# A change to a kernel

A Trainium2 kernel in raw Bass. Each change is traced through the code before it is run; then its result is given, and at the end why.

## The inputs

The reference program's inputs, by name, type and shape:

~~~text
x: float32 [8, 256, 256]
cond_64: float32 [8, 64]
fside_16xSxS_0: float32 [16, 256, 256]
mask_BxS_bk0: bool [8, 256]
L0_cond_wt: float32 [8, 256]
L0_cond_wg: float32 [8, 64]
L0_cond_w_gate: float32 [8, 256, 128]
L0_cond_w_up: float32 [8, 256, 128]
L0_cond_w_down: float32 [8, 128, 256]
L0_cond_sw_gate: float32 [256, 256]
L0_cond_sw_up: float32 [256, 256]
L0_cond_sw_down: float32 [256, 256]
L0_ffn_Wg: float32 [256, 8]
L0_ffn_bg: float32 [8]
L0_ffn_W1: float32 [8, 256, 512]
L0_ffn_b1: float32 [8, 512]
L0_ffn_W2: float32 [8, 512, 256]
L0_ffn_b2: float32 [8, 256]
L1_cond_g_in: float32 [256]
L1_cond_null_attn_bias: float32 [16]
L1_cond_Wq: float32 [256, 1024]
L1_cond_Wkv: float32 [256, 128]
L1_cond_Wo: float32 [1024, 256]
L1_cond_g_out: float32 [256]
L1_ffn_gate_w: float32 [16, 256]
L1_ffn_expert_bias: float32 [16]
L1_ffn_w1: float32 [16, 128, 256]
L1_ffn_b1: float32 [16, 128]
L1_ffn_w2: float32 [16, 256, 128]
L1_ffn_b2: float32 [16, 256]
L1_ffn_w3: float32 [16, 128, 256]
L1_ffn_b3: float32 [16, 128]
L1_ffn_sw1: float32 [256, 256]
L1_ffn_sb1: float32 [256]
L1_ffn_sw2: float32 [256, 256]
L1_ffn_sb2: float32 [256]
L1_ffn_sw3: float32 [256, 256]
L1_ffn_sb3: float32 [256]
~~~

## The kernel

This version passes the check below. Parts that the changes do not touch are left out, as marked.

~~~python
from contextlib import ExitStack
import concourse.bass as bass
from concourse import mybir
F32 = mybir.dt.float32
F16 = mybir.dt.float16
I32 = mybir.dt.int32
U32 = mybir.dt.uint32
U8 = mybir.dt.uint8
ALU = mybir.AluOpType
ACT = mybir.ActivationFunctionType
AX_X = mybir.AxisListType.X
P = 128
BATCH, SEQ, DIM = 8, 256, 256
# ... lines 14 to 16 left out
PAIRS = 2 * TOKENS
# ... lines 18 to 22 left out
HEADS, DH = 16, 64
# ... lines 24 to 33 left out
NPAIR = HEADS // 2
# ... lines 35 to 65 left out
class Ring:
    def __init__(self, sem, name, depth=RING, part_of=None):
        self.sems = part_of.sems[:depth] if part_of else [sem(f"{name}{r}") for r in range(depth)]
        self.count = part_of.count if part_of else [0] * depth
class RingOf(Ring):
    def __init__(self, *parts):
        self.sems = [s for ring, a, z in parts for s in ring.sems[a:z]]
        self.count = [n for ring, a, z in parts for n in ring.count[a:z]]
class Again(Ring):
    def __init__(self, *parts):
        self.sems, self.count = [s for s, n in parts], [n for s, n in parts]
class Use:
    def __init__(self, ring, tiles, dmas=1):
        self.sems, self.dmas = ring.sems, dmas
        self.before = list(ring.count)
        depth = len(ring.sems)
        for r in range(depth):
            ring.count[r] += 16 * dmas * len(range(r, tiles, depth))
        self.after = list(ring.count)
# ... lines 85 to 143 left out
class Attention:
    def __init__(self, sem, loads):
# ... lines 146 to 174 left out
        self.blocks_stored = None
        self.blocks_loaded = None
# ... lines 177 to 183 left out
def build(nc, io):
    ctx = ExitStack()
    with ctx:
# ... lines 187 to 213 left out
        c_wo = c_wo.rearrange("p (j n) -> p j n", j=NPAIR)
# ... lines 215 to 352 left out
        ffn_y = [b[:, 0:DIM] for b in (psY, psM)]
        rows_x = psX[:, :].rearrange("p (k i n) -> p k i n", k=KD, i=QT)
        keys_values_x = psX[:, 0:SEQ]
        values_x = psX[:, SEQ:SEQ + QT * DH].rearrange("p (i n) -> p i n", i=QT)
        y0_dram = nc.dram_tensor("y0_scratch", [TOKENS, DIM], F32, kind="Internal").ap()
        d_in = nc.dram_tensor("d_rows", [16 * TOKENS, ZROW], F32, kind="Internal").ap()
        blocks_dram = nc.dram_tensor("c_blocks", [4, 4, P, PIECE], F32, kind="Internal").ap()
        def by_tile(dram):
            return dram.rearrange("(t p) d -> t p d", p=P)
        def dram_tile(dram, t):
            return by_tile(dram)[bass.ds(t, 1), :, :].rearrange("o p d -> (o p) d")
        consts_made = sem("consts_made")
        first_loaded = sem("first_loaded")
        consts_loaded = sem("consts_loaded")
        x_loaded = sem("x_loaded")
        logitsT_done, logitsT_ready = sem("logitsT_done"), sem("logitsT_ready")
        def done_dmas(use, s0, off):
            each, depth = 16 * use.dmas, len(use.sems)
            return (each // depth) * s0 + each * (off // depth + 1) + use.before[off % depth]
        def wait_dma(eng, use, s0, off):
            eng.wait_ge(use.sems[off % len(use.sems)], done_dmas(use, s0, off))
        def wait_slot_free(eng, use, s0, off):
            wait(eng, use.sems[off % RING], done_dmas(use, s0, off) - 16 * use.dmas)
        def wait_dmas(eng, use):
            for s, n in zip(use.sems, use.after):
                eng.wait_ge(s, n)
        slots_stored, results_moved, tokens_stored = (Ring(sem, n) for n in ("slots_stored", "results_moved", "tokens_stored"))
        rows_gathered_deep = Ring(sem, "rows_gathered", ROWS_DEEP)
        rows_gathered = Ring(sem, "rows_gathered", ROWS, part_of=rows_gathered_deep)
        w1_loaded = Ring(sem, "w1_loaded")
        x_chunk = Use(slots_stored, RING)
        def slot_rows(f, off):
            ring = d_rows if f.name == "df" else rows
            return ring[:, off % len(f.loaded.sems), 0:DIM]
        def rows_landed(f, s0, off):
            return f.loaded.sems[off % len(f.loaded.sems)], done_dmas(f.loaded, s0, off)
        def stage(name, experts, src, loads, eps):
            s = Stage(sem, name, experts, src, 16 * loads, eps)
            s.pair_dram = nc.dram_tensor(f"{name}_pairs", [PAIRS + s.NT * P, DIM], F32, kind="Internal").ap() if name != "a" else None
            s.slot_dram = nc.dram_tensor(f"{name}_slots", [s.NT * P, DIM], F32, kind="Internal").ap() if name == "a" else None
            s.slots_stored = {"a": lambda: Use(slots_stored, (s.NT + 1) // PAIR), "b": lambda: Use(results_moved, s.NT), "d": lambda: None}[name]()
            s.gathered = Use(results_moved, TT, dmas=2) if name == "a" else None
            s.all_routed = 3 if name == "b" else 2
            s.experts = (s.routed, 1) if name == "d" else (s.experts_known, 4)
            s.token_stored = Use(tokens_stored, TT) if name == "b" else None
            return s
        def ffn(name, n, hw, hk, kind, st, w_in, w_out, b_in, b_out):
            f = Ffn(sem, name, n, hw, hk, kind, st, w_in, w_out, b_in, b_out)
            f.loaded = Use(rows_gathered_deep if kind == "leaky" else rows_gathered, n) if kind != "silu" else None
            f.outs = n if kind == "gelu" else (n + 1) // PAIR
            f.h_read = f.h_pre if kind == "gelu" else f.h_ready
            return f
        A = stage("a", 8, io["x"], 4, 1e-20)
        B = stage("b", 8, y0_dram, 3, 1e-9)
        D = stage("d", 16, None, 20, 1e-10)
        fA = ffn("af", A.NT, 256, 1, "leaky", st=A,
                 w_in=lambda j, k, t: a_wr[:, t % (DEEP * PAIR), k * 2 * P + j * P:k * 2 * P + (j + 1) * P],
                 w_out=lambda j, e: one(a_down, e), b_in=None, b_out=None)
        fB = ffn("bf", B.NT, 512, 4, "gelu", st=B,
                 w_in=lambda j, k, r: b_w1[:, r, (k * 4 + j) * P:(k * 4 + j + 1) * P],
                 w_out=lambda j, e: b_w2[:, bass.ds(e, 1), j, :].rearrange("p o n -> p (o n)"),
                 b_in=lambda e: one(b_b1, e).unsqueeze(2).to_broadcast([P, 4, P]), b_out=lambda e: one(b_b2, e))
        fD = ffn("df", D.NT, 256, 1, "silu", st=D,
                 w_in=lambda j, k, t: d_wr[:, t % (DEEP * PAIR), k * 2 * P + j * P:k * 2 * P + (j + 1) * P],
                 w_out=lambda j, e: one(d_w2, e), b_in=lambda j, e: d_b13[:, j, bass.ds(e, 1)], b_out=lambda e: one(d_b2, e))
        a_xT = a_xT.rearrange("p (k t) -> p k t", k=KD)
        def a_x_of(k, q):
            return a_xT[:, k, q * QUAD * P:(q + 1) * QUAD * P]
        def d_x_of(k, q):
            both = acc[:, QUAD * q:QUAD * q + QUAD, :].rearrange("p t n -> p (t n)")
            return both.rearrange("p (b k n) -> p b k n", b=QUAD // QT, k=KD)[:, :, k, :]
        A.rt, B.rt = rt_a, rt_b
        A.shared = Shared(sem, "as", A.tokT_ready, QUAD, a_x_of, a_hT.rearrange("p (r c t) -> p r c t", r=2, c=CHUNKS),
                          a_parts.rearrange("p (r n t) -> p r n t", r=KEPT, n=2), a_sgu, a_sdown, None)
        B.shared = None
        D.shared = Shared(sem, "ds", D.tokT_ready, QUAD // QT, d_x_of, None, d_parts, d_s13, d_s2, d_sb13)
        B.token_ready, D.token_ready = A.combined, sem("d_token_ready")
        D.dispatched = Use(RingOf((rows_gathered_deep, ROWS, ROWS_DEEP)), 4 * BATCH)
        A.ffn, B.ffn, D.ffn = fA, fB, fD
        fA.tiles, fD.tiles = (lambda f: lambda p: range(PAIR * p, min(PAIR * p + PAIR, f.n)))(fA), (lambda f: lambda p: range(PAIR * p, min(PAIR * p + PAIR, f.n)))(fD)
        fA.w_ring, fA.w_of = a_wr, lambda e: a_gu[:, bass.ds(e, 1), :, :].rearrange("p o k n -> p (o k n)")
        fD.w_ring, fD.w_of = d_wr, lambda e: d_w13[:, bass.ds(e, 1), :, :].rearrange("p o k n -> p (o k n)")
        fB.w1 = Use(w1_loaded, fB.n)
        rows_loaded = RingOf((w1_loaded, 0, RING), (slots_stored, 0, RING))
        fD.loaded = Use(rows_loaded, fD.n)
        D.slots_stored = Use(rows_gathered, fD.n)
        class Experts:
            def __init__(self, eng, f, depth=RING):
                self.eng, self.f, self.depth = eng, f, depth
                self.registers = [eng.alloc_register(f"{f.name}_expert{r}") for r in range(depth)]
            def fetch(self, s0, o):
                if live(s0, o, self.f.n):
                    self.eng.reg_load(self.registers[o % self.depth], tile_expert[0:1, bass.ds(s0 + o, 1)])
            def of(self, o):
                return self.eng.snap(self.registers[o % self.depth], min_val=0, max_val=self.f.st.E - 1)
        def logits_of(st, a, z):
            bank, at = (psL, 0) if a < HALF else (psM, HALF)
            return bank[:, (a - at) * st.E:(z - at) * st.E]
        def pe_turn_tokens(pe, st, rows, t, banks, u):
            wait(pe, st.tokT_ready, t - len(banks) + 1)
            for k in range(KD):
                last = pe.transpose(banks[u % len(banks)][:, k, :], rows[:, k * P:(k + 1) * P], ident[:, :])
            last.then_inc(st.tok_turned, 1)
        def pe_warm(pe):
            pe.wait_ge(consts_made, 2)
            for _ in range(8):
                pe.matmul(psM[:, 0:P], ones_f[:, :], ones_f[:, :], start=True, stop=True)
        def pe_cond_logits(pe):
            pe.wait_ge(cond_step, 1)
            pe.matmul(psM[:, 0:64], ones_f[0:64, :], cg[:, :, :].rearrange("p b e -> p (b e)"), start=True, stop=True
                      ).then_inc(cond_step, 1)
        def pe_router_quads(pe, st, w):
            def turn_back(q):
                pe.wait_ge(logitsT_ready, q + 1)
                for t in range(QUAD * q, QUAD * q + QUAD):
                    at = (t % QUAD) * P
                    pe.transpose(logits_of(st, t, t + 1), logitsT[0:st.E, q % 2, at:at + P], ident[0:st.E, 0:st.E]
                                 ).then_inc(st.logits_done, 1)
            def direct(q):
                for t in range(QUAD * q, QUAD * q + QUAD):
                    pe.wait_ge(st.tokT_ready, t + 1)
                    for k in range(KD):
                        last = pe.matmul(logits_of(st, t, t + 1), a_xT[:, k, t * P:(t + 1) * P], w[:, k, :],
                                         start=(k == 0), stop=(k == KD - 1))
                    last.then_inc(st.logits_done, 1)
            quads = TT // QUAD
            for q in range(quads + 1):
                if q < quads:
                    pe.wait_ge(x_chunk.sems[q], 16)
                for t in range(QUAD * q, min(QUAD * q + QUAD, TT)):
                    pe_turn_tokens(pe, st, acc[:, t, :], t, quad_x, t)
                if q == 1:
                    pe.wait_ge(first_loaded, 16 * len(first))
                    pe_cond_logits(pe)
                if 1 <= q < quads:
                    pe.wait_ge(st.tokT_ready, QUAD * q)
                    for k in range(KD):
                        last = pe.matmul(psH[0:st.E, (q - 1) % 2, :], w[:, k, :],
                                         st.shared.x_of(k, q - 1), start=(k == 0), stop=(k == KD - 1))
                    last.then_inc(logitsT_done, 1)
                if q == quads:
                    pe.wait_ge(cond_step, 3)
                if q >= 2:
                    turn_back(q - 2)
                if q == quads:
                    direct(q - 1)
        def pe_router_turn(pe, st, t):
            pe.wait_ge(st.token_ready, t + 1)
            pe_turn_tokens(pe, st, xr[:, t % RING, :], t, router_x, t)
        def pe_router_logits(pe, st, w, t):
            pe.wait_ge(st.tokT_ready, t + 1)
            for k in range(KD):
                last = pe.matmul(logits_of(st, t, t + 1), xrT[:, t % 2, k, :], w[:, k, :],
                                 start=(k == 0), stop=(k == KD - 1))
            last.then_inc(st.logits_done, 1)
        def pe_keep_clock(pe, n):
            for _ in range(n):
                pe.transpose(psY[:, 0:P], ident[:, :], ident[:, :])
        def pe_counts(pe, st):
            n = TT * st.E
            pe.wait_ge(st.onehot_ready, 2)
            oh_et = oh16[:, 0:n].rearrange("p (t e) -> p e t", e=st.E)
            pe.matmul(psM[:, 0:n], before16[:, :], oh_et, start=True, stop=True)
            pe.matmul(psM[:, n:2 * n], ones16[:, :], oh_et, start=True, stop=True).then_inc(st.prefix_done, 1)
        def pe_expert_row(pe, st):
            pe.wait_ge(st.experts_known, 2)
# ... lines 519 to 650 left out
        def act_shared_rest_d(act, sh):
            act.wait_ge(D.routed, D.all_routed)
            act.wait_ge(sh.h_ready, UNITS)
            wait_dmas(act, D.slots_stored)
# ... lines 655 to 849 left out
        def ask_w1(eng, experts, f, s0, o):
            experts.fetch(s0, o)
            e = experts.of(o)
            eng.dma_start(b_w1[:, o % RING, :], io["b_w1"][bass.ds(e, 1), :, :].rearrange("o p n -> (o p) n")
                          ).then_inc(f.w1.sems[o % RING], 16)
# ... lines 855 to 882 left out
        def dve_ffn_b(dve, f):
            experts = Experts(dve, f)
            def body(s0, u):
# ... lines 886 to 892 left out
                if live(s0, u - 2, f.n):
# ... lines 894 to 896 left out
                    wait_slot_free(dve, f.st.slots_stored, s0, u - 2)
# ... lines 898 to 901 left out
        def dve_ffn_pairs(dve, f):
# ... lines 903 to 918 left out
            def results(p):
                n, stored = len(f.tiles(p)), f.st.slots_stored
# ... lines 921 to 1128 left out
                if st is B and t >= ROWS:
                    pool.wait_ge(f.turned, t - ROWS + 1)
                elif st is A and t >= ROWS_DEEP:
                    pool.wait_ge(f.turned, (t - ROWS_DEEP) // PAIR + 1)
                landed, _ = rows_landed(f, 0, t)
                pool.indirect_dma_start(out=slot_rows(f, t), out_offset=None, in_=st.src,
                                        in_offset=bass.IndirectOffsetOnAxis(ap=inv[:, t:t + 1], axis=0)).then_inc(landed, 16)
        def pool_scatter_rows(pool, st, t):
            if t == 0:
                pool.wait_ge(st.routed, 2)
            pool.wait_ge(st.ffn.y_out, t + 1)
            pool.indirect_dma_start(out=st.pair_dram, out_offset=bass.IndirectOffsetOnAxis(ap=home[:, t:t + 1], axis=0),
                                    in_=ys[:, t % RING, :], in_offset=None).then_inc(st.slots_stored.sems[t % RING], 16)
        def pool_scatter_results(pool, st):
            f = st.ffn
            for t in range(st.NT):
                if t % PAIR == 0:
                    pool.wait_ge(f.y_out, t // PAIR + 1)
                    pool.wait_ge(st.homed, 2 * (t // PAIR) + 2)
                pool.indirect_dma_start(out=st.pair_dram, out_offset=bass.IndirectOffsetOnAxis(ap=home[:, t:t + 1], axis=0),
                                        in_=d_ys[:, t % ROWS, :], in_offset=None).then_inc(st.slots_stored.sems[t % ROWS], 16)
        def sp_load_rows(sp, st):
            f = st.ffn
            sp.wait_ge(*st.experts)
            wait_dmas(sp, st.dispatched)
            at = [sp.alloc_register(f"{f.name}_start{r}") for r in range(RING)]
            for t in range(f.n):
                if t >= ROWS:
                    p = (t - ROWS) // PAIR
                    sp.wait_ge(f.turned, p + 1)
                    sp.wait_ge(st.homed, 2 * p + 2)
                sp.reg_load(at[t % RING], tile_start[0:1, t:t + 1])
                row = sp.snap(at[t % RING], min_val=0, max_val=16 * TOKENS - P)
                sp.dma_start(d_rows[:, t % ROWS, :], d_in[bass.ds(row, P), :]).then_inc(f.loaded.sems[t % ROWS], 16)
        def load_results(eng, st, tiles):
            for t in tiles:
                if t < TT - SUMMED:
                    eng.dma_start(pair_rows_d[:, t, :, :], pair_rows(st, t)).then_inc(st.gathered.sems[t], 16)
                else:
                    own = t - (TT - SUMMED)
                    eng.dma_start(sum_rows[:, own, :, :], pair_rows(st, t)).then_inc(st.summed.sems[own], 16)
        def sp_combine(sp, st):
            wait_dmas(sp, st.slots_stored)
            load_results(sp, st, range(0, TT - SUMMED))
            for t in range(TT):
                sp.wait_ge(st.combined, t + 1)
                sp.dma_start(dram_tile(io["out"], t), x2[:, t, :]).then_inc(out_stored.sems[t % RING], 16)
            wait_dmas(sp, out_stored)
        def pool_slots(pool, st, between=None):
            behind = ROWS + 3
            for t in range(ROWS, st.NT + behind):
                if t >= behind:
                    pool_scatter_rows(pool, st, t - behind)
                if t < st.NT:
                    pool_gather_rows(pool, st, t, t + 1)
                if between is not None:
                    between(pool, t)
        def pool_gather_results(pool, st):
            pool.wait_ge(st.routed, st.all_routed)
            wait_dmas(pool, st.slots_stored)
            for t in range(TT):
                if t >= RING:
                    pool.wait_ge(st.combined, t - RING + 1)
                for c in range(2):
                    pool.indirect_dma_start(out=gat[:, t % RING, c, :], out_offset=None, in_=st.slot_dram,
                                            in_offset=bass.IndirectOffsetOnAxis(ap=slot_u[:, c * TT + t:c * TT + t + 1], axis=0)
                                            ).then_inc(st.gathered.sems[t % RING], 16)
        def pair_rows(st, t):
            pairs = st.pair_dram[0:PAIRS, :].rearrange("(t p c) d -> t p c d" if st is D else "(c t p) d -> t p c d", c=2, p=P)
            return pairs[bass.ds(t, 1), :, :, :].rearrange("o p c d -> (o p) c d")
        def sp_store_slots(sp, st):
            f, tiles = st.ffn, by_tile(st.slot_dram).rearrange("t p d -> p t d")
            for p in range(f.outs):
                n, at = len(f.tiles(p)), PAIR * (p % 2)
                sp.wait_ge(f.y_out, p + 1)
                sp.dma_start(tiles[:, PAIR * p:PAIR * p + n, :], ys[:, at:at + n, :]).then_inc(st.slots_stored.sems[p % RING], 16)
        def sp_store_tokens(sp, st, store):
            def body(s0, u):
                sp.wait_ge(st.combined, s0 + u + 1)
                store(s0, u)
            steps(sp, TT, body, 0, 0)
        C = Attention(sem, 16 * 5)
        first_pair = Use(tokens_stored, 1)
        C.blocks_stored = Use(RingOf((tokens_stored, 0, 2)), NPAIR * BATCH)
        C.blocks_loaded = Use(RingOf((tokens_stored, 2, 4)), NPAIR * BATCH)
        tokens_stored.count = C.blocks_stored.after + C.blocks_loaded.after
        def pe_null(pe):
            pe.wait_ge(C.kT_fixed, 2)
            for j in range(NPAIR):
                last = pe.matmul(psM[:, 0:DIM], nv2[:, 0:1].to_broadcast([P, P]), c_wo[:, j, :], start=(j == 0), stop=(j == NPAIR - 1))
            last.then_inc(C.null_mm, 1)
        def pe_queries(pe, k, j, odd, b):
            if j == 0:
                pe.wait_ge(C.xnT_ready, 2 * b + 2)
            wait(pe, C.qr_ready, k if k < 2 else k - k % 2)
            for c in range(KD):
                last = pe.matmul(psY[:, (k % 2) * SEQ:(k % 2 + 1) * SEQ], c_wq[:, c, j * P:(j + 1) * P], c_xnT[:, odd, c, :],
                                 start=(c == 0), stop=(c == KD - 1))
            last.then_inc(C.qr_mm, 1)
        def pe_scores(pe, p, j, b):
            pe.wait_ge(C.qr_ready, p + 1)
            if j == 0:
                pe.wait_ge(C.kvT_ready, 3 * b + 2)
            wait(pe, C.score_ready, 2 * (p - 1))
            for i, (a, z) in enumerate(((0, KEYS0), (KEYS0, KEYS))):
                for o in range(2):
                    half = slice(DH * o, DH * o + DH)
                    last = pe.matmul(psS[j % 2][:, o, a:z], c_qr[half, j % 2, i * P:(i + 1) * P], c_kT[half, i:i + z - a],
                                     start=True, stop=True)
            last.then_inc(C.s_mm, 1)
        def pe_sum(pe, p, j, b):
            wait_dma(pe, C.blocks_loaded, 0, p)
            if j == 0:
                pe.wait_ge(C.v_ready, b + 1)
            wait(pe, C.o_ready, p - p % 2)
            sums = psL[:, :].rearrange("p (i r a q) -> p i r a q", i=QT, r=2, q=32)[:, :, p % 2, :, :]
            weights = c_x2[p % 4][:, :, 0:2 * (QT + 1), :].rearrange("p a (o i) q -> p o i a q", o=2)
            for n, queries, blocks in ((0, slice(0, QT), slice(0, QT)), (1, slice(1, QT), slice(QT, QT + 1))):
                for o in range(2):
                    last = pe.matmul(sums[DH * o:DH * o + DH, queries, :, :],
                                     c_v[:, b % 2, n, :], weights[:, o, blocks, :, :], start=(n == 0), stop=(n == 1))
            last.then_inc(C.pv_mm, 1)
        def pe_out(pe, p, j, b):
            pe.wait_ge(C.o_ready, p + 1)
            if j == 0:
                wait(pe, C.out_raw, 2 * b)
            for i in range(QT):
                last = pe.matmul(psM[:, i * DIM:(i + 1) * DIM], c_oT[:, i, p % 2, :], c_wo[:, j, :],
                                 start=(j == 0 and i == 0), stop=(j == NPAIR - 1), skip_group_check=True)
            last.then_inc(C.wo_mm, 1)
        def pe_rows(pe, b):
            pe.wait_ge(C.xn_ready, 2 * b + 2)
            wait(pe, C.v_ready, b)
            if b >= 3:
                pe.wait_ge(D.tokT_ready, b - 2)
            for i in range(QT):
                for k in range(KD):
                    last = pe.transpose(rows_x[:, k, i, :], c_xn[:, i, k * P:(k + 1) * P], ident[:, :])
            last.then_inc(C.xn_turned, 1)
        def pe_kv(pe, b, odd):
            pe.wait_ge(C.xnT_ready, 2 * b + 2)
            for k in range(KD):
                last = pe.matmul(keys_values_x, c_wkv[:, k, :], c_xnT[:, odd, k, :],
                                 start=(k == 0), stop=(k == KD - 1))
            last.then_inc(C.kv_mm, 1)
        def pe_v_turn(pe, b):
            pe.wait_ge(C.kvT_ready, 3 * b + 3)
            for i in range(QT):
                last = pe.transpose(values_x[:, i, :], c_vT[DH:P, i * P:(i + 1) * P], ident[DH:P, DH:P])
            last.then_inc(C.v_turned, 1)
        def pe_z_turn(pe, b):
            if b == BATCH - 1:
                pe.wait_ge(D.psx_read, 2 * b - 1)
            elif b == BATCH - 2:
                pe.wait_ge(D.tokT_ready, b)
            else:
                pe.wait_ge(C.v_ready, b + 3)
            pe.wait_ge(D.token_ready, 4 * b + 2)
            for i in range(QT):
                for k in range(KD):
                    last = pe.transpose(rows_x[:, k, i, :], d_stage[:, b % 2, 0, i, k * P:(k + 1) * P], ident[:, :])
            last.then_inc(D.tok_turned, 1)
        def pe_z_logits(pe, b, bank):
            pe.wait_ge(D.tokT_ready, b + 1)
            zT = acc[:, QT * b:QT * b + QT, :].rearrange("p i n -> p (i n)").rearrange("p (k i n) -> p k i n", k=KD, i=QT)
            for i in range(QT):
                for k in range(KD):
                    last = pe.matmul(bank[:, 16 * i:16 * i + 16], zT[:, k, i, :], d_gw[:, k, :], start=(k == 0), stop=(k == KD - 1))
            last.then_inc(D.logits_done, 1)
# ... lines 1298 to 1340 left out
        def pe_batch(pe, b, odd, first, last):
            pairs = NPAIR * BATCH
            for k in range(NPAIR // 2):
                a = NPAIR * b + 2 * k
                x = a - LAG
                for p in (a + 2, a + 3):
                    if p < pairs:
                        pe_scores(pe, p, p % NPAIR, p // NPAIR)
                for s in (x, x + 1):
                    if s >= 0:
                        pe_sum(pe, s, s % NPAIR, s // NPAIR)
# ... lines 1352 to 1359 left out
                for p in (a + 4, a + 5):
                    if p < pairs:
                        pe_queries(pe, p, p % NPAIR, p // NPAIR % 2, p // NPAIR)
                if k == 2 and last:
                    pe.wait_ge(D.weights_loaded, D.loads)
                    pe.wait_ge(C.qr_ready, pairs)
# ... lines 1366 to 1368 left out
                for s in (x, x + 1):
                    if s >= 0:
                        pe_out(pe, s, s % NPAIR, s // NPAIR)
# ... lines 1372 to 1386 left out
        def pe_attention(pe):
# ... lines 1388 to 1399 left out
            first = NPAIR * (BATCH - 1)
            for j in range(NPAIR - LAG, NPAIR, 2):
                for i in (j, j + 1):
                    pe_sum(pe, first + i, i, BATCH - 1)
                if j == NPAIR - LAG:
# ... lines 1405 to 1455 left out
        def act_load_d(act, p):
            n = p - NPAIR - 12
# ... lines 1458 to 1481 left out
        def act_batch(act, b, odd, first, last):
            for j in range(NPAIR):
                p = 8 * b + j
                more = not (last and j == NPAIR - 1)
                if first and j == 5:
                    act_rowsT(act, b + 1, 1 - odd)
                if j % 2 == 0 and p + 2 < NPAIR * BATCH:
# ... lines 1489 to 1530 left out
        def dve_first_batch(dve):
            for i, landed in enumerate((first_pair.sems[0], C.pairs_loaded)):
                row = x2[:, i, :]
                dve.wait_ge(landed, first_pair.after[0] if i == 0 else 16)
# ... lines 1535 to 1574 left out
        def dve_blocks(dve, p, j, o):
            n = ORDER.index(o)
            dve.wait_ge(C.p_ready, 4 * p + 2 * n + 2)
            if p >= 4 and n == 0:
                wait_dma(dve, C.blocks_stored, 0, p - 4)
            nc.vector.transpose(out=c_x1[p % 4][:, :, (QT + 1) * o:(QT + 1) * (o + 1), :].rearrange("p b i q -> p i b q"),
                                in_=c_p[:, j % 2, o, 1:1 + BLOCK].rearrange("p (i b q) -> p i b q", b=4, q=32)).then_inc(C.blocks_turned, 1)
        def dve_o(dve, p):
            dve.wait_ge(C.pv_mm, p + 2)
            wait_dma(dve, C.blocks_loaded, 0, p)
            wait_dma(dve, C.blocks_loaded, 0, p + 1)
# ... lines 1586 to 1747 left out
        def dve_batch(dve, b, odd, first, last):
            for j in range(NPAIR):
                p = 8 * b + j
                more = not (last and j == NPAIR - 1)
# ... lines 1752 to 1777 left out
        def dve_attention(dve):
# ... lines 1779 to 1795 left out
            for j in range(NPAIR - LAG - 2, NPAIR, 2):
                dve_o(dve, NPAIR * (BATCH - 1) + j)
# ... lines 1798 to 1881 left out
        def pool_dispatch(pool, b, n):
# ... lines 1883 to 1888 left out
            pool.indirect_dma_start(out=d_in, out_offset=bass.IndirectOffsetOnAxis(ap=t_dest[:, b % 2, n:n + 1], axis=0),
                                    in_=d_stage[:, b % 2, c, i, :], in_offset=None).then_inc(D.dispatched.sems[n], 16)
        def pool_batch(pool, b, odd, first, last):
            for j in range(NPAIR):
                p = 8 * b + j
                over = (j + 2) // NPAIR
                for n, o in enumerate(ORDER):
                    early = j == 6 and b + 2 < BATCH
                    h = 2 * j + n - 12 if early else 2 * j + n if first else 2 * j + n + 2
                    due = early or (h <= 2 * QT and not last)
                    if due:
                        pool_pairs_wait(pool, b + 2 if early else b + 1, h)
                    if j == 4 and n == 0:
                        pool.wait_ge(C.xn_ready, 2 * b + 2)
                    if not (last and over):
                        pool_bm(pool, b + over, p + 2, (j + 2) % NPAIR, o)
                    if due:
                        pool_pairs(pool, b + 2 if early else b + 1, h)
                    if (j, n) == ((3, 0) if first else (2, 1)) and not last:
                        pool_row_rstd(pool, b + 1)
                    if j == 4 and n == 0:
                        pool_add_bias(pool, b)
                    if j in (4, 5) and b >= 3:
                        pool_dispatch(pool, b - 3, 2 * (j - 4) + n)
                    if j == 6 and n == 1 and last:
                        pool_stage_free(pool, b - 1, 0)
                        pool_stage_free(pool, b - 1, 1)
                        for m in range(2 * QT):
                            pool_dispatch(pool, b - 2, m)
                    if (j, n) == ((7, 0) if last else (6, 1)) and not first:
                        pool_out_rstd(pool, b - 1)
                    if j == 7 and n == 1 and not first:
                        pool.wait_ge(C.z_step, 2 * b)
                        pool_z(pool, b - 1)
                        pool_z_again(pool, b - 1)
        def pool_biases(pool, t):
            n = t - RING - 20
            if n == 0:
                pool.wait_ge(C.loaded, C.loads)
            if n in (0, 1):
                a = (0, KEYS - 1)[n]
                pool.tensor_copy(c_bias[:, :, a:a + 1].rearrange("p h o -> p (h o)"), nullb[:, :]).then_inc(C.bias_ready, 1)
            elif n in (2, 4):
                a = (1, KEYS0 + P)[(n - 2) // 2]
                own = c_bias[:, :, a:a + P].rearrange("p h (b k) -> p h b k", b=4)
                pool.affine_select(out=own, in_=own, compare_op=ALU.is_ge, fill=-HIDDEN_KEY, base=0,
                                   pattern=[[0, HEADS], [-1, 4], [-4, 32]], channel_multiplier=1).then_inc(C.bias_ready, 1)
            elif n == 6:
                pool.memset(stage_flat, 0.0).then_inc(C.bias_ready, 1)
        def pool_attention(pool):
            for mask in c_mp:
                for a in (0, KEYS - 1):
                    pool.memset(mask[:, a:a + 1], 0.0).then_inc(C.bias_ready, 1)
            pool.wait_ge(C.bias_ready, 9)
            for p in range(2):
                for o in ORDER:
                    pool_bm(pool, 0, p, p, o)
            pool_row_rstd(pool, 0)
            batches(pool, pool_batch)
            pool_out_rstd(pool, BATCH - 1)
            pool.wait_ge(C.z_step, 2 * BATCH)
            pool_z(pool, BATCH - 1)
            pool_z_again(pool, BATCH - 1)
            for b in (BATCH - 2, BATCH - 1):
                for n in range(2 * QT):
                    pool_dispatch(pool, b, n)
        def sp_first_pairs(sp):
            for landed, i in ((first_pair.sems[0], 0), (C.pairs_loaded, 1)):
                sp.dma_start(c_gat[:, i, :, :], pair_rows(B, i)).then_inc(landed, 16)
        def sp_pairs(sp, b):
            wait(sp, B.combined, 2 * b)
            for i in range(QT):
                sp.dma_start(c_gat[:, i, :, :], pair_rows(B, 2 * b + i)).then_inc(C.pairs_loaded, 16)
        def sp_clear_rows(sp):
            sp.wait_ge(C.bias_ready, 5)
            first_rows = d_in.rearrange("(e s) n -> e s n", e=16)[:, 0:P, :].rearrange("e p n -> p e n")
            sp.dma_start(first_rows, stage_zero.unsqueeze(1).to_broadcast([P, 16, ZROW])).then_inc(D.zeroed, 16)
        def sp_store_blocks(sp, p):
            r = p % 4
            sp.wait_ge(C.blocks_turned, 3 * p + 3)
            if p >= 4:
                wait_dma(sp, C.blocks_loaded, 0, p - 4)
            sp.dma_start(blocks_dram[r].rearrange("a (k b) m -> (a k) (b m)", b=4), c_x1[p % 4].rearrange("p b n q -> p (b n q)")
                         ).then_inc(C.blocks_stored.sems[p % 2], 16)
        def sp_load_blocks(sp, p):
            r = p % 4
            wait_dma(sp, C.blocks_stored, 0, p)
            wait(sp, C.o_ready, p - 3)
            if p >= 2:
                wait_dma(sp, C.blocks_loaded, 0, p - 2)
            sp.dma_start(c_x2[p % 4].rearrange("p a n q -> p a (n q)"), blocks_dram[r].rearrange("a s m -> s a m")
                         ).then_inc(C.blocks_loaded.sems[p % 2], 16)
        def sp_attention(sp):
            sp_clear_rows(sp)
            wait_dmas(sp, B.slots_stored)
            sp_first_pairs(sp)
            sp_pairs(sp, 1)
# ... lines 1986 to 1998 stand in the diff
            load_broadcast(sp, d_b2, "d_b2", D.weights_loaded)
        def weighted(st, c, u, t, dst, base):
            return nc.vector.scalar_tensor_tensor(out=dst, in0=gat[:, u, c, :], scalar=gates[:, c, t:t + 1], in1=base,
                                                  op0=ALU.mult, op1=ALU.add)
        block = ctx.enter_context(nc.Block())
        out_stored = Use(tokens_stored, TT)
        first = [(a_wt, "a_wt"), (condT, "condT"), (a_wgT, "a_wgT")]
        small = [(b_wg, "b_wg"), (d_gw, "d_gw"), (g_in, "g_in"),
                 (nv2, "nv2"), (nk2, "nk2")]
        spread = [(b_bg, "b_bg"), (d_eb, "d_eb"), (g_out, "g_out"), (d_sb2, "d_sb2"), (nvb, "nvb"), (nullb, "nullb"), (mask8, "mask")]
        again = Again((A.weights_loaded, A.loads), (B.weights_loaded, B.loads), (C.loaded, C.loads), (first_loaded, 16 * len(first)),
                      (consts_loaded, 16 * (len(small) + len(spread))), (x_loaded, 16), (D.zeroed, 16), (C.pairs_loaded, 16 * (TT - 1)))
        D.gathered = Use(RingOf((rows_loaded, 0, ROWS), (again, 0, 2)), TT - SUMMED)
        D.summed = Use(RingOf((again, 2, 2 + SUMMED)), SUMMED)
        def load_all(eng, pairs, s):
            for dst, name in pairs:
                eng.dma_start(dst[:], io[name]).then_inc(s, 16)
        @block.sync
        def _(sp):
            x_tiles = io["x"].rearrange("(t p) d -> p t d", p=P)
            for q in range(TT // QUAD):
                sp.dma_start(acc[:, q * QUAD:(q + 1) * QUAD, :], x_tiles[:, q * QUAD:(q + 1) * QUAD, :]
                             ).then_inc(x_chunk.sems[q], 16)
            for dst, name in ((a_sgu, "a_sgu"), (a_sdown, "a_sdown"), (a_gu, "a_gu"), (a_down, "a_down")):
                sp.dma_start(dst, io[name]).then_inc(A.weights_loaded, 16)
            load_all(sp, small, consts_loaded)
            for dst, name in spread:
                load_broadcast(sp, dst[:], name, consts_loaded)
            sp.dma_start(b_w2, io["b_w2"]).then_inc(B.weights_loaded, 16)
            sp.dma_start(b_b1, io["b_b1"]).then_inc(B.weights_loaded, 16)
            load_broadcast(sp, b_b2, "b_b2", B.weights_loaded)
            def store_y0(s0, u):
                sp.dma_start(dram_tile(y0_dram, s0 + u), xr[:, u, :]).then_inc(B.token_stored.sems[u], 16)
            sp_store_slots(sp, A)
            sp_store_tokens(sp, A, store_y0)
            sp_first_w1(sp, fB)
            sp.wait_ge(fB.turned, RING)
            sp.dma_start(x2[:, :, :], x_tiles).then_inc(x_loaded, 16)
            for n, (dst, name) in enumerate(((c_wq, "c_wq"), (c_wkv, "c_wkv"), (c_wo, "c_wo"))):
                sp.wait_ge(fB.turned, 2 * RING + 2 * n)
                sp.dma_start(dst, io[name]).then_inc(C.loaded, 16)
            bias = io["fside"].rearrange("h (i p) j -> i p h j", p=P)
            sp.dma_start(c_bias[:, :, 1:KEYS0], bias[0, :, :, 0:P]).then_inc(C.loaded, 16)
            sp.wait_ge(fB.turned, 4 * RING)
            sp.dma_start(c_bias[:, :, KEYS0:KEYS - 1], bias[1]).then_inc(C.loaded, 16)
            sp_attention(sp)
            sp_load_rows(sp, D)
            sp_combine(sp, D)
        @block.scalar
        def _(act):
            load_all(act, first, first_loaded)
            act_router_quads(act, A)
            act_route(act, A)
            act_shared_keep(act, A.shared, 0)
            act_experts(act, A)
            act_shared_keep(act, A.shared, 1)
            act_expert_row(act, A)
            act_rows(act, A)
            act_shared_keep(act, A.shared, 2)
            act_ffn_pairs(act, fA)
            act_shared_rest_a(act, A.shared)
            act_route(act, B)
            act_experts(act, B)
            act_expert_row(act, B)
            act_rows(act, B)
            nc.scalar.activation(a_wgT[:, :], a_wgT[:, :], ACT.Gelu)
            act_ffn_b(act, fB)
            act_attention(act)
            act_dispatch_end(act)
            act_ffn_pairs(act, fD)
            act_shared_rest_d(act, D.shared)
        n_consts = 16 * (len(small) + len(spread))
        cond_step = sem("cond_step")
        @block.gpsimd
        def _(pool):
            pool.memset(ident[:, :], 0.0).then_inc(consts_made, 1)
            pool.memset(ones_f[:, :], 1.0).then_inc(consts_made, 1)
            pool.memset(minus_half[:, :], -0.5).then_inc(consts_made, 1)
            pool.memset(ones16[:, :], 1.0).then_inc(consts_made, 1)
            pool.memset(not_first[:, :, :], 1.0).then_inc(consts_made, 1)
# ... lines 2079 to 2266 left out
~~~

## The check

Each version is built for the chip and then run in the instruction-level simulator with its race detector on. The run must end, and the outputs must be finite and agree with the reference within bounds. A version can fail by a data race, a semaphore race, a deadlock, NaN or inf, wrong values, a read of memory that it has not written, or a refusal by the build. The simulator fills memory that was never written with NaN and refuses most reads of bytes that still belong to an earlier tile. The race detector takes semaphore waits and drains, with what follows from them, as order. Queue order serves between TensorE's matmuls and transposes, except in the row-tile case below; on another engine it does not order a compute instruction's write after an earlier compute instruction's read, whatever the distance. It also counts as data races, when nothing orders them, two engines on one PSUM bank and 32-partition quadrant, reads included; two matmuls from different row tiles of one tiling mode into one bank and quadrant; and two Pool instructions in which different Q7 cores both read or both write the same 16 partitions, the cores being counted from each operand's start partition. A wait on an engine's compute instruction covers its earlier compute instructions. Most reads of SBUF or PSUM bytes last written under another tensor's name are refused, padding included.

## Change 1, to the kernel above

~~~diff
--- before.py
+++ after.py
@@ -1986,13 +1986,16 @@
             sp.wait_ge(fB.y_out, B.NT)
             pairs = NPAIR * BATCH
             for a in range(0, pairs, 2):
-                for p in (a, a + 1):
-                    sp_store_blocks(sp, p)
-                for p in (a, a + 1):
-                    sp_load_blocks(sp, p)
+                sp_store_blocks(sp, a)
+                if a >= 2:
+                    for p in (a - 2, a - 1):
+                        sp_load_blocks(sp, p)
+                sp_store_blocks(sp, a + 1)
                 for e in (a - NPAIR, a - NPAIR + 1):
                     if 0 <= e < 8:
                         sp.dma_start(d_w13[:, e:e + 1, :, :], io["d_w13"][:, e:e + 1, :, :]).then_inc(D.weights_loaded, 16)
+            for p in (pairs - 2, pairs - 1):
+                sp_load_blocks(sp, p)
             sp.wait_ge(C.o_ready, pairs)
             sp.wait_ge(D.weights_loaded, D.loads)
             sp.dma_start(d_w13[:, 8:16, :, :], io["d_w13"][:, 8:16, :, :]).then_inc(D.weights_loaded, 16)
~~~

### Trace

1. The diff, in order.
 - Loop head: the old order per `a` was store a, store a+1, load a, load a+1. The new order is store a, then (for `a >= 2`) load a-2, load a-1, then store a+1. It touches `c_x1`, `blocks_dram`, `c_x2` and the semaphores of `C.blocks_stored` and `C.blocks_loaded`.
 - The `d_w13` prefetch stays after these, now behind different waits.
 - After the loop: loads pairs-2 and pairs-1, with `pairs` = 8·8 = 64, so 62 and 63.

2. Coverage. a=0: store 0, store 1. a=2: store 2, load 0, load 1, store 3. a=4: store 4, load 2, load 3, store 5. a=30: store 30, load 28, load 29, store 31. a=62: store 62, load 60, load 61, store 63; then loads 62 and 63. Every index appears once, so the totals in `Use(..., NPAIR * BATCH)` still hold: 32 DMAs per semaphore.

3. Does `blocks_dram[r]`, r = p % 4, get overwritten too early? Store 4 waits `wait_dma(sp, C.blocks_loaded, 0, p - 4)`, load 0, which was issued at a=2. Store 5 waits load 1, also issued at a=2. Store 62 waits load 58, issued at a=60. Each awaited load is already issued, so there is neither an overwrite nor an SP self-wait.

4. Is `c_x1[p % 4]` safe? `dve_blocks` waits `C.blocks_stored` for p-4 before it writes the slot. `c_x2[p % 4]` is covered by `wait(sp, C.o_ready, p - 3)` in the load. Both waits remain on the printed paths.

5. Can the delay of the loads form a cycle? Load 0 now needs store 2, hence `blocks_turned >= 9`, hence DVE blocks for p=2. PE issues scores a+2, a+3 before sums a-LAG, a-LAG+1. With a LAG of 2, sum 0 comes at a=2, after scores 4 and 5, while scores 2 were issued at a=0. The tails `range(NPAIR - LAG, NPAIR, 2)` and `range(NPAIR - LAG - 2, NPAIR, 2)` put `dve_o` about one further step behind the sums. With LAG 2 that is `dve_o` of a-4, needing load a-3, needing only store a-2. A larger LAG gives more room. The value of LAG and the body of `dve_batch` are left out, so the cycle is not excluded fully, but nothing printed forms it.

6. How many stores are in flight on one semaphore? The store increments `C.blocks_stored.sems[p % 2]` by 16. `C.blocks_stored` is `RingOf((tokens_stored, 0, 2))`, depth 2, so stores 0 and 2 share sems[0]. `done_dmas` gives load p the target 16·(p//2 + 1) + before: with before called S, load 0 waits for S+16 and load 2 for S+32.
 In the old order load 0 waited for S+16 before SP reached store 2, so only one store was in flight per semaphore.
 In the new order SP issues store 0 (sems[0]), store 1 (sems[1]), store 2 (sems[0]), and only then load 0 waits for S+16.

7. Does something else hold store 2 until store 0 has landed? Store 2 waits `C.blocks_turned >= 9` and, being below 4, nothing on `blocks_loaded`. DVE's turn of p=2 waits `p_ready`, and its wait on `blocks_stored` starts at p >= 4. No printed wait on the path requires store 0's completion. The Trainium skill's DMA page states that a DMA's 16 increments come from engines finishing independently, that completion is not FIFO per issuing engine, and that two DMAs in flight on one semaphore let the earlier one's wait pass on the later one's increments. So load 0's wait can be met by a mixture of stores 0 and 2.

8. Middle trip, a=30: store 30 waits load 26, which implies store 26. Store 28 was issued at a=28, and its first printed waiter on SP is load 28, after store 30. DVE's wait before turning p=30 is for store 26. Odd stores: store 31 follows load 29, which waited for store 29, so sems[1] carries one store at a time. The fault is on the even semaphore, at a=2.

9. Loads on their semaphores: load p waits load p-2 when p >= 2. Load 2 waits load 0 before issue, so `blocks_loaded` keeps one in flight each. The final loads 62 and 63 do the same.

10. Prefetch of `d_w13`: for e=0 at a=8 it now follows load 7's wait for `o_ready >= 4` instead of load 9's for 6. Which older buffer its bytes overlay is left out; no fault can be stated from it.

11. Weighing: the shared even semaphore of `blocks_stored` is certain to be unordered, at store 2 against load 0's wait. In simulated time store 0 probably lands long before store 2, so values would likely be right, but the race detector judges ordering. A data race on `blocks_dram[0]` follows from the same weak wait but depends on it. A cycle through the unseen LAG is less likely. The forecast is a semaphore race at the wait on `C.blocks_stored.sems[0]`.

Verdict before the run: it fails with a semaphore race (chance of passing: 6 in 100).

### Result

The version failed with a semaphore race.

~~~text
SemaphoreRace: SP (I-211) waits for semaphore $114 tokens_stored0 >= 96, which can be met by SP (I-205) (incremented it to 96) and also by SP (I-209) (incremented it to 112): on hardware the wait may pass after either.
~~~

## Trying a fix

Steps 6 and 7 found this fault. SP (I-211) is load 0's wait on `tokens_stored0`; stores 0 and 2 (I-205, I-209) raise it to 96 and 112. Store p must wait for store p - 2 before issue; placing this in `sp_store_blocks` keeps the new interleaving and covers every trip.

~~~diff
--- before.py
+++ after.py
@@ -1967,4 +1967,6 @@
             r = p % 4
             sp.wait_ge(C.blocks_turned, 3 * p + 3)
+            if p >= 2:
+                wait_dma(sp, C.blocks_stored, 0, p - 2)
             if p >= 4:
                 wait_dma(sp, C.blocks_loaded, 0, p - 4)
~~~

Store p's increments now follow all of store p - 2's, so the waits of SP and DVE for the earlier store have one meaning. The new wait is for a store already issued, so it adds no cycle, and no count changes. Two risks were hidden by the first fault: a deadlock if the left-out LAG or DVE order needs load a - 1 before turn a, and the earlier `d_w13` prefetch over bytes of an unseen buffer. Both seem unlikely. Chance of passing: 86 in 100.

The patched version passed the check.

The run confirms that waiting for store p - 2 removes the race and that no deadlock hid behind it; the patched version was not run on a chip. It cures the fault. "Store p must wait" is too strong: a separate semaphore would also do. The overlap of stores 0 and 2 is given up, while the loads stay behind store a. For odd p the wait repeats step 8's order. Matching I-numbers to stores assumed the left-out `RING` and `TOKENS`.

## Why change 1 failed

The rule comes from the Trainium skill's page on DMA bandwidth and descriptors: when two DMAs in flight share one semaphore, the later one's increments can satisfy a wait that is meant to count only the earlier one. A later DMA's increments are safe when they are ordered after that wait, or after the increments that it counts. Before the change, load a's wait for store a stood between store a and store a + 2 in SP's order.

A chip could be harmed: by that page store 2's early increments can fill the count, and load 0 can read stale `blocks_dram[0]`.

The trace in hindsight. Steps 6 and 7 decided it, and they hold. With S likely 80, 64 from `B.token_stored` and 16 from `first_pair`, the targets of step 6 give the message's values.

Step 5 rested on an assumed LAG and an unseen `dve_batch`, and step 10 left the bytes under `d_w13` open. The patched version keeps the new order, so its run shows neither a deadlock nor a reported race from them in the simulator. Step 11's dependent race on `blocks_dram[0]` is removed along with the weak wait.

To carry over. When a change issues DMAs further ahead of the waits on their completion, recount how many can be in flight on each completion semaphore. The ring that was deep enough for the old order may put two unfinished DMAs on one semaphore.
